# A change to a kernel

A Trainium2 kernel in raw Bass. Each change is traced through the code before it is run; then its result is given, and at the end why.

## The inputs

From the reference program:

~~~python
kernel_name = 'mk_gps_d1_gnn_r8_82fce6'
~~~

The reference program's inputs, by name, type and shape:

~~~text
x: float32 [6250, 256]
src: int32 [106250]
dst: int32 [106250]
edge_attr_16: float32 [106250, 16]
L0_gnn_W1: float32 [256, 256]
L0_gnn_att_src1: float32 [8, 32]
L0_gnn_att_dst1: float32 [8, 32]
L0_gnn_W_e1: float32 [16, 256]
L0_gnn_att_e1: float32 [8, 32]
L0_gnn_b1: float32 [256]
L0_gnn_W2: float32 [256, 256]
L0_gnn_att_src2: float32 [8, 32]
L0_gnn_att_dst2: float32 [8, 32]
L0_gnn_W_e2: float32 [16, 256]
L0_gnn_att_e2: float32 [8, 32]
L0_gnn_b2: float32 [256]
L0_mix_W_qkv: float32 [256, 768]
L0_mix_b_qkv: float32 [768]
L0_mix_W_out: float32 [256, 256]
L0_mix_b_out: float32 [256]
L0_ffn_router_w1: float32 [256, 128]
L0_ffn_router_b1: float32 [128]
L0_ffn_router_w2: float32 [128, 6]
L0_ffn_router_b2: float32 [6]
L0_ffn_expert_w1: float32 [6, 256, 256]
L0_ffn_expert_b1: float32 [6, 256]
L0_ffn_expert_w2: float32 [6, 256, 256]
L0_ffn_expert_b2: float32 [6, 256]
L0_ffn_expert_w3: float32 [6, 256, 256]
L0_ffn_expert_b3: float32 [6, 256]
~~~

## The kernel

This version passes the check below. Parts that the changes do not touch are left out, as marked.

~~~python
from contextlib import ExitStack
import numpy as np
import concourse.bass as bass
from concourse import mybir
F32 = mybir.dt.float32
BF16 = mybir.dt.bfloat16
I32 = mybir.dt.int32
U32 = mybir.dt.uint32
ALU = mybir.AluOpType
ACT = mybir.ActivationFunctionType
AX = mybir.AxisListType
P = 128
N = 6250
E = 106250
F = 256
H = 8
C = F // H
D_EDGE = 16
NEXP = 6
NB = 50
NP = NB * P
GT = P // H
NG = -(-E // (P * GT))
T = NG * GT
EP = T * P
ROW = F + H
WIN = P + 1
BIG = 1e38
# ... lines 29 to 35 stand in the diff
    nc.vector.bn_aggr(mv, stats)
def build(nc, x, src_t, dst_t, dst_g, first_row, last_row, edge_b, W1, as1, ad1, We1, ae1, b1, W2, as2, ad2, We2,
          ae2, b2, Wqkv, bqkv, Wout, bout, rw1, rb1, rw2, rb2, ew1, eb1, ew2, eb2, ew3, eb3, out):
    with ExitStack() as top:
        def sb(name, shape, dt=F32, ctx=top):
            return ctx.enter_context(nc.sbuf_tensor(name, shape, dt))
        def pb(name, shape, ctx):
            return ctx.enter_context(nc.psum_tensor(name, shape, F32))
        def sem(name, ctx):
            return ctx.enter_context(nc.semaphore(name))
        table = [nc.dram_tensor(f"table{l}", (NP, ROW), F32).ap() for l in range(2)]
        score_dst = [nc.dram_tensor(f"score_dst{l}", (H, NP), F32).ap() for l in range(2)]
        ident = sb("ident", [P, P])
        acc = sb("acc", [P, 2, NP])
        sep = sb("sep", [P, NG, P + 1], BF16)
        same = sb("same", [P, NG, P + 1], BF16)
        ends = sb("ends", [P, NG, 2, 3])
# ... lines 53 to 60 left out
        wext = sb("wext", [P, 2, 2, ROW])
        wdst = sb("wdst", [P, 2, 2, H])
        wedge = sb("wedge", [P, 2, H, H])
# ... lines 64 to 66 left out
        vw = sb("vw", [P, 2, F])
        bvw = sb("bvw", [P, F])
        kvw = sb("kvw", [P, 2, F])
        cst = sb("cst", [P, 4])
        prepare(nc, sb, pb, sem, locals())
        blocks(nc, sb, pb, sem, locals())
        for layer in range(2):
            edges(nc, sb, pb, sem, locals())
            join(nc, sb, pb, sem, locals())
            if layer == 0:
                second_table(nc, sb, pb, sem, locals())
        last(nc, sb, pb, sem, locals())
def prepare(nc, sb, pb, sem, v):
    ident, sep, same, ends = v["ident"], v["sep"], v["same"], v["ends"]
    src_sb, rel, islast, first_sb = v["src_sb"], v["rel"], v["islast"], v["first_sb"]
    row_iota, kmask, hsel = v["row_iota"], v["kmask"], v["hsel"]
    wext, wdst, wedge, gbias = v["wext"], v["wdst"], v["wedge"], v["gbias"]
    wq, bq, vw, bvw, cst = v["wq"], v["bq"], v["vw"], v["bvw"], v["cst"]
    with ExitStack() as ctx:
        def tmp(name, shape, dt=F32):
            return sb(name, shape, dt, ctx)
# ... lines 88 to 108 left out
        ones = tmp("ones", [P, P])
# ... lines 110 to 149 left out
        def _(sp):
            for to, of in loads:
                sp.dma_start(to, of).then_inc(s_in, 16)
        @block.gpsimd
        def _(pool):
# ... lines 155 to 161 left out
            nc.gpsimd.memset(ones[:], 1.0).then_inc(s_iota, 1)
        @block.vector
        def _(vec):
# ... lines 165 to 189 left out
            for l in range(2):
                for j, to in ((0, wext[:, :, l, F:ROW]), (1, wdst[:, :, l, :])):
# ... lines 192 to 194 left out
                    nc.vector.tensor_reduce(to, prod[:].rearrange("p a (h c) -> p a h c", c=C), AX.X, ALU.add)
                    vec.drain()
                nc.vector.tensor_tensor(prod[:, 0, :], we[:, l, :], att[:, 3 * l + 2, :], ALU.mult)
                vec.drain()
                nc.vector.tensor_reduce(we_h[:, l, :], prod[:, 0, :].rearrange("p (h c) -> p h c", c=C), AX.X, ALU.add)
                vec.drain()
                nc.vector.tensor_tensor(wedge[:, l], we_h[:, l, :].unsqueeze(1).broadcast_to((P, H, H)),
                                        bmask[:].unsqueeze(2).broadcast_to((P, H, H)), ALU.mult)
            nc.vector.tensor_reduce(means[:, 0:2], wq[:], AX.X, ALU.add)
            nc.vector.tensor_reduce(means[:, 2:3], bq[:], AX.X, ALU.add)
            vec.drain()
            nc.vector.tensor_single_scalar(means[:, 0:3], means[:, 0:3], 1.0 / F, ALU.mult)
            vec.drain()
            for a in range(2):
                nc.vector.tensor_scalar(wq[:, a, :], wq[:, a, :], means[:, a:a + 1], None, ALU.subtract)
            nc.vector.tensor_scalar(bq[:], bq[:], means[:, 2:3], None, ALU.subtract)
            for a in range(2):
                nc.vector.tensor_scalar(bvb[:, a, :], ones[:], bv[:, a:a + 1], None, ALU.mult)
# ... lines 213 to 216 left out
            nc.vector.tensor_copy(vw[:], mm0[:].rearrange("p (b f) -> p b f", b=2))
            nc.vector.tensor_tensor(bvw[:], mm1[:, 0:F], bo[:], ALU.add)
        @block.tensor
        def _(pe):
            pe.wait_ge(s_ready, 1)
            for b in range(2):
                for a in range(2):
                    last = nc.tensor.transpose(tp[:, b * F + a * P:b * F + a * P + P], wv[:, a, b * P:b * P + P], ident[:])
            last.then_inc(s_t, 1)
            pe.wait_ge(s_tc, 1)
            for a in range(2):
                for b in range(2):
                    nc.tensor.matmul(mm0[:, a * F:a * F + F], wvT[:, b, a * P:a * P + P], wo[:, b, :],
                                     start=(b == 0), stop=(b == 1))
            for b in range(2):
                last = nc.tensor.matmul(mm1[:, 0:F], bvb[:, b, :], wo[:, b, :], start=(b == 0), stop=(b == 1))
            last.then_inc(s_mm, 1)
def blocks(nc, sb, pb, sem, v):
    ident, acc, wext, wdst, cst = v["ident"], v["acc"], v["wext"], v["wdst"], v["cst"]
    vw, kvw, x = v["vw"], v["kvw"], v["x"]
    table, score_dst = v["table"][0], v["score_dst"][0]
    with ExitStack() as ctx:
        def tmp(name, shape, dt=F32):
            return sb(name, shape, dt, ctx)
        wk = tmp("wk", [P, 2, F])
        bk = tmp("bk", [P, F])
        kmean = tmp("kmean", [P, 3])
# ... lines 244 to 263 stand in the diff
        inode = tmp("inode", [P, NB], I32)
        ones = tmp("ones_b", [P, 1])
        norm = tmp("norm", [P, 2])
# ... lines 267 to 280 stand in the diff
        def _(sp):
            sp.dma_start(wk[:], v["Wqkv"][:, F:2 * F].rearrange("(a p) f -> p a f", p=P)).then_inc(s["w_in"], 16)
            sp.dma_start(bk[:], v["bqkv"].rearrange("(a f) -> a f", a=1)[:, F:2 * F].broadcast_to((P, F))).then_inc(s["w_in"], 16)
# ... lines 284 to 322 stand in the diff
            nc.vector.tensor_reduce(kmean[:, 0:2], wk[:], AX.X, ALU.add)
            nc.vector.tensor_reduce(kmean[:, 2:3], bk[:], AX.X, ALU.add)
            vec.drain()
            nc.vector.tensor_single_scalar(kmean[:], kmean[:], 1.0 / F, ALU.mult)
            vec.drain()
            for a in range(2):
# ... lines 329 to 359 stand in the diff
            nc.vector.sem_inc(s["fin"], 1)
            vec.wait_ge(s["finp"], 1)
            nc.vector.tensor_single_scalar(inv[:], inv[:], EPS_NORM, ALU.max)
            vec.drain()
            nc.vector.reciprocal(inv[:], inv[:])
            vec.drain()
            nc.vector.tensor_single_scalar(inv[:], inv[:], float(N) ** -0.5, ALU.mult)
            vec.drain()
            for a in range(2):
                op = nc.vector.tensor_scalar(kxs[:, a, :], ps_kx[a][:, 0:F + 1], inv[:, a:a + 1], None, ALU.mult)
            op.then_inc(s["fin"], 1)
# ... lines 371 to 485 stand in the diff
    ident, acc, sep, same, ends = v["ident"], v["acc"], v["sep"], v["same"], v["ends"]
    parts, src_sb, rel, islast = v["parts"], v["src_sb"], v["rel"], v["islast"]
    first_sb, row_iota, wedge = v["first_sb"], v["row_iota"], v["wedge"]
    table, score_dst = v["table"][layer], v["score_dst"][layer]
    with ExitStack() as ctx:
        def tmp(name, shape, dt=F32):
            return sb(f"e{layer}_{name}", shape, dt, ctx)
        idx = tmp("idx", [P, 2, GT], I32)
        rows = [tmp(f"rows{q}", [P, GT, ROW]) for q in range(2)]
        win = tmp("win", [P, 2, P])
        winT = tmp("winT", [P, 2, P])
        eattr = tmp("eattr", [P, 2, 2, P])
        hot = tmp("hot", [P, 2, GT, WIN])
        hotT = tmp("hotT", [P, 4, P])
        sepg = tmp("sepg", [P, P + 1], BF16)
        al = tmp("al", [P, P])
        lr = tmp("lr", [P, P])
# ... lines 503 to 510 left out
        ps_al = pb(f"e{layer}_ps_al", [P, 512], ctx)
        ps_pr = [pb(f"e{layer}_ps_pr{q}", [P, 512], ctx) for q in range(2)]
        ps_hot = pb(f"e{layer}_ps_hot", [P, 512], ctx)
        ps_sum = [pb(f"e{layer}_ps_sum{q}", [P, 2, F], ctx) for q in range(4)]
        names = ("idx", "rows0", "rows1", "win0", "win1", "eattr0", "eattr1", "hot", "winT", "winTc", "hotT", "hotTc",
                 "scores", "leaky", "turned", "less", "ex", "prob", "probT", "msg", "sum", "window", "taken")
# ... lines 517 to 522 left out
        def _(sp):
            first = [sp.alloc_register(f"e{layer}_sp{k}") for k in range(GT)]
            def fetch(g, q, h):
                sp.wait_ge(s["scores"], g + 1)
                plain(sp)
                sp.reg_load(first, first_sb[0:1, bass.ds(g * GT, GT)])
                for k in range(GT):
                    at = sp.snap(first[k], min_val=0, max_val=N)
                    sp.dma_start(win[H * k:H * k + H, q, :], score_dst[:, bass.ds(at, P)]).then_inc(s[f"win{q}"], 16)
                sp.dma_start(eattr[:, q], v["edge_b"][:, bass.ds(g * 2, 2), :]).then_inc(s[f"eattr{q}"], 16)
            with sp.Fori(0, NG // 2) as i:
# ... lines 534 to 536 left out
        def _(pool):
            pool.sem_inc(s_on, 1)
            def gather(g, q):
                pool.wait_ge(s["msg"], 16 * g + 1)
                plain(pool)
                if True:
                    nc.gpsimd.tensor_copy(idx[:, q, :], src_sb[:, bass.ds(g * GT, GT)]).then_inc(s["idx"], 1)
                for k in range(GT):
# ... lines 545 to 548 left out
                    nc.gpsimd.indirect_dma_start(
                        out=rows[q][:, k, :], out_offset=None, in_=table,
                        in_offset=bass.IndirectOffsetOnAxis(ap=idx[:, q, k:k + 1], axis=0)).then_inc(s[f"rows{q}"], 16)
# ... lines 552 to 555 left out
        def _(vec):
# ... lines 557 to 565 left out
            def message(g, q, k):
# ... lines 567 to 569 left out
                nc.vector.tensor_tensor(
                    msg[:, k % 4, :].rearrange("p (h c) -> p h c", c=C),
                    rows[q][:, k, 0:F].rearrange("p (h c) -> p h c", c=C),
                    ps_pr[q][:, H * k:H * k + H].unsqueeze(2).broadcast_to((P, H, C)), ALU.mult).then_inc(s["msg"], 1)
            def leaky(g, q, i):
                vec.wait_ge(s["scores"], g + 3)
                vec.wait_ge(s[f"rows{q}"], 256 * i + 256)
# ... lines 577 to 579 left out
                nc.vector.scalar_tensor_tensor(lr[:], al[:], 0.2, al[:], ALU.mult, ALU.max).then_inc(s["leaky"], 1)
            def highest(g):
                nc.vector.tensor_copy(sepg[:], sep[:, bass.ds(g, 1), :].rearrange("p a b -> p (a b)"))
                vec.drain()
                vec.wait_ge(s["turned"], g + 1)
                nc.vector.tensor_tensor_scan(peak[:], sepg[:, 0:P], ps_al[:, P:2 * P], -BIG, ALU.add, ALU.max)
                vec.drain()
            def less_highest(g):
                nc.vector.tensor_tensor_scan(seg[:, ::-1], sepg[:, 1:P + 1][:, ::-1], peak[:, ::-1], -BIG, ALU.add, ALU.max)
                vec.drain()
                nc.vector.tensor_tensor(less[:], ps_al[:, P:2 * P], seg[:], ALU.subtract).then_inc(s["less"], 1)
# ... lines 591 to 605 left out
            def probability(g):
                if not isinstance(g, int) or g > 0:
                    vec.wait_ge(s["probT"], g)
                nc.vector.tensor_tensor(prob[:], ex[:], seg[:], ALU.mult).then_inc(s["prob"], 1)
            def step(g, q, i, softmax=True, ahead=True):
                n, p = g + 1, 1 - q
                for k in range(GT):
                    message(g, q, k)
                    if softmax and k == 1:
                        one_hots(n, p, 3)
                    if ahead and k == 5:
                        one_hots(g + 2, q, 0)
                    if softmax and k == 6:
                        leaky(n, p, i if p == 1 else i + 1)
                    if softmax and k == 7:
                        highest(n)
                    if softmax and k == 8:
                        less_highest(n)
                    if ahead and k == 9:
                        one_hots(g + 2, q, 1)
                    if softmax and k == 10:
                        running(n)
                    if softmax and k == 11:
                        whole(n)
                    if softmax and k == 12:
                        inverse()
                    if softmax and k == 13:
                        probability(n)
                    if ahead and k == 14:
                        one_hots(g + 2, q, 2)
            vec.sem_inc(s["msg"], 32)
# ... lines 637 to 654 left out
        def _(act):
            first = [act.alloc_register(f"e{layer}_act{k}") for k in range(GT)]
            def win_copy(g):
                act.wait_ge(s["winT"], g + 1)
                act.wait_ge(s["scores"], g + 2)
                nc.scalar.activation(winT[:, 0, :], ps_al[:, 2 * P:3 * P], ACT.Copy).then_inc(s["winTc"], 1)
            def hot_copy(g, r):
                act.wait_ge(s["hotT"], 4 * g + r + 1)
                nc.scalar.activation(hotT[:], ps_hot[:].rearrange("p (k e) -> p k e", k=4), ACT.Copy).then_inc(s["hotTc"], 1)
# ... lines 664 to 666 left out
            def window(g, k, at):
# ... lines 668 to 670 left out
                nc.scalar.activation(acc[:, :, bass.ds(at[k], P)], ps_sum[k % 4][:, :, 0:P], ACT.Copy).then_inc(s["window"], 1)
                nc.scalar.activation(parts[:, bass.ds(g * GT + k, 1)].rearrange("p t a b -> p (t a) b"),
                                     ps_sum[k % 4][:, :, 0:P + 1:P], ACT.Copy).then_inc(s["taken"], 1)
            def step(g, q, softmax=True, ahead=True):
                act.reg_load(first, first_sb[0:1, bass.ds(g * GT, GT)])
                at = [act.snap(first[k], min_val=0, max_val=N) for k in range(GT)]
                for k in range(GT):
                    window(g, k, at)
                    if softmax and k == 1:
                        hot_copy(g + 1, 3)
                    if softmax and k == 8:
                        exps(g + 1)
                    if ahead and k == 8:
                        win_copy(g + 2)
                    if ahead and k in (5, 9, 14):
                        hot_copy(g + 2, {5: 0, 9: 1, 14: 2}[k])
            act.sem_inc(s["window"], 1)
            act.sem_inc(s["taken"], 4)
            act.sem_inc(s["ex"], 1)
# ... lines 690 to 702 left out
        def _(pe):
            def turn_win(g, q, i):
# ... lines 705 to 707 left out
                nc.tensor.transpose(ps_al[:, 2 * P:3 * P], win[:, q, :], ident[:]).then_inc(s["winT"], 1)
# ... lines 709 to 713 left out
            def scores(g, q, r, i):
                if r == 0:
                    pe.wait_ge(s["winTc"], g + 1)
                    pe.wait_ge(s[f"eattr{q}"], 16 * i + 16)
                    for a in range(2):
                        nc.tensor.matmul(ps_al[:, 64 * a:64 * a + 64], eattr[:, q, a, :],
                                         wedge[:, layer].rearrange("p b h -> p (b h)"), start=(a == 0), stop=False,
                                         skip_group_check=True)
# ... lines 722 to 728 left out
            def turn_alpha(g):
                pe.wait_ge(s["leaky"], g + 1)
                nc.tensor.transpose(ps_al[:, P:2 * P], lr[:], ident[:]).then_inc(s["turned"], 1)
            def turn_prob(g, q):
                pe.wait_ge(s["prob"], g + 1)
                nc.tensor.transpose(ps_pr[q][:, 0:P], prob[:], ident[:]).then_inc(s["probT"], 1)
# ... lines 735 to 741 left out
            def step(g, q, i, softmax=True, ahead=True):
                n, p, m, j = g + 1, 1 - q, g + 2, i + 1
                for k in range(GT):
                    total(g, q, k)
                    if softmax and k == 1:
                        turn_hot(n, p, 3)
                    if softmax and k == 2:
                        scores(n, p, 3, None)
                    if softmax and k == 6:
                        turn_alpha(n)
                    if ahead and k == 8:
                        turn_win(m, q, j)
                    if ahead and k in (9, 10, 15):
                        scores(m, q, {9: 0, 10: 1, 15: 2}[k], j)
                    if ahead and k in (5, 9, 14):
                        turn_hot(m, q, {5: 0, 9: 1, 14: 2}[k])
                    if softmax and k == 13:
                        turn_prob(n, p)
# ... lines 760 to 764 left out
            pe.sem_inc(s["sum"], 16)
            pe.sem_inc(s["scores"], 2)
# ... lines 767 to 775 left out
def join(nc, sb, pb, sem, v):
# ... lines 777 to 779 left out
    with ExitStack() as ctx:
        def tmp(name, shape, dt=F32):
            return sb(f"j{layer}_{name}", shape, dt, ctx)
# ... lines 783 to 800 left out
        def put_rows(eng, which):
            first = [eng.alloc_register(f"j{layer}_{which}_{k}") for k in range(8)]
# ... lines 803 to 834 left out
        def _(vec):
            for what in range(3):
                nc.vector.tensor_tensor(picked[:, what].rearrange("p k g e -> p k (g e)"),
                                        ends[:, :, :, what].rearrange("p g e -> p (g e)").unsqueeze(1).broadcast_to((P, GT, 2 * NG)),
                                        kmask[:].unsqueeze(2).broadcast_to((P, GT, 2 * NG)), ALU.mult).then_inc(s_picked, 1)
# ... lines 840 to 854 left out
            for half in range(2):
# ... lines 856 to 862 left out
                nc.vector.tensor_tensor(b[:], mx[:], b[:], ALU.subtract).then_inc(s_w, 1)
# ... lines 864 to 889 left out
            vec.sem_inc(s_total, 1)
            put_rows(vec, 0)
def second_table(nc, sb, pb, sem, v):
    acc, wext, wdst, gbias = v["acc"], v["wext"], v["wdst"], v["gbias"]
    table, score_dst = v["table"][1], v["score_dst"][1]
    with ExitStack() as ctx:
        hT = sb("h2T", [P, 2, 2, P], F32, ctx)
        row = sb("row2", [P, 2, ROW], F32, ctx)
        sd = sb("sd2", [H, NP], F32, ctx)
        ps_row = [pb(f"ps2_row{q}", [P, 512], ctx) for q in range(2)]
        ps_sd = [pb(f"ps2_sd{q}", [P, 512], ctx) for q in range(2)]
        s_h, s_row, s_rowc, s_sdc, s_sd, s_on = (sem("t2_" + n, ctx) for n in ("h", "row", "rowc", "sdc", "sd", "on"))
# ... lines 902 to 904 left out
        def _(act):
            act.sem_inc(s_on, 1)
            with act.Fori(0, NB // 2) as i:
                for q in range(2):
# ... lines 909 to 911 left out
                    for a in range(2):
                        op = nc.scalar.activation(hT[:, q, a, :], acc[:, a, bass.ds(at * P, P)], ACT.Relu, bias=gbias[:, 0, a:a + 1])
                    op.then_inc(s_h, 1)
        @block.tensor
        def _(pe):
            pe.sem_inc(s_row, 2)
            with pe.Fori(0, NB // 2) as i:
                for q in range(2):
# ... lines 920 to 923 left out
                    for a in range(2):
                        nc.tensor.matmul(ps_row[q][:, 0:ROW], hT[:, q, a, :], wext[:, a, 1, :], start=(a == 0), stop=(a == 1))
                    for a in range(2):
                        op = nc.tensor.matmul(ps_sd[q][0:H, 0:P], wdst[:, a, 1, :], hT[:, q, a, :], start=(a == 0), stop=(a == 1))
                    op.then_inc(s_row, 1)
        @block.vector
        def _(vec):
            vec.sem_inc(s_rowc, 2)
            vec.sem_inc(s_sdc, 2)
            def rows(at, q, i):
                vec.wait_ge(s_row, at + 3)
                if i is not None:
                    vec.wait_ge(s_out[q], 16 * i)
                nc.vector.tensor_copy(row[:, q, :], ps_row[q][:, 0:ROW]).then_inc(s_rowc, 1)
                nc.vector.tensor_copy(sd[:, bass.ds(at * P, P)], ps_sd[q][0:H, 0:P]).then_inc(s_sdc, 1)
            rows(0, 0, None)
            rows(1, 1, None)
            with vec.Fori(1, NB // 2) as i:
                for q in range(2):
                    rows(2 * i + q, q, i)
        @block.sync
        def _(sp):
            with sp.Fori(0, NB // 2) as i:
                for q in range(2):
                    sp.wait_ge(s_rowc, 2 * i + q + 3)
                    sp.dma_start(table[bass.ds((2 * i + q) * P, P), :], row[:, q, :]).then_inc(s_out[q], 16)
            sp.wait_ge(s_sdc, NB + 2)
            sp.dma_start(score_dst, sd[:]).then_inc(s_sd, 16)
            sp.wait_ge(s_sd, 16)
            for q in range(2):
                sp.wait_ge(s_out[q], 16 * (NB // 2))
def last(nc, sb, pb, sem, v):
# ... lines 956 to 962 stand in the diff
        ew = tmp("ew", [P, 3, NEXP, 2, F])
        eb = tmp("eb", [P, 2, NEXP, 2])
        eb3 = tmp("eb3", [NEXP, F])
        rw1 = tmp("rw1", [P, 2, P])
        rb1 = tmp("rb1", [P, 1])
        rw2 = tmp("rw2", [P, NEXP])
        rb2 = tmp("rb2", [P, NEXP])
        xb = tmp("xb", [P, 2, 2, F])
        xn = tmp("xn", [P, 2, F])
        base = tmp("base", [P, 2, F])
        stats = tmp("stats", [P, 2, 6])
        mv = tmp("mv", [P, 2, 2])
        eps = tmp("eps", [P, 2])
        rstd = tmp("rstd", [P, 2])
        xnT = tmp("xnT", [P, 2, CH])
        qc = tmp("qc", [P, 2, F])
        q2 = tmp("q2", [P, 2, F])
# ... lines 980 to 982 left out
        q2T = tmp("q2T", [P, 2, CH])
        gT = tmp("gT", [P, 2, CH])
        x2 = tmp("x2", [P, 2, 2, F])
        yn = tmp("yn", [P, 2, F])
        yT = tmp("yT", [P, 2, 2, CH])
        rhT = tmp("rhT", [P, CH])
# ... lines 989 to 996 left out
        gateT = tmp("gateT", [NEXP, CH])
        h1 = tmp("h1", [P, 2, CH])
        h2 = tmp("h2", [P, 2, CH])
        res = tmp("res", [P, 2, 2, F])
        ps_t, ps_q, ps_m, ps_r, ps_h1, ps_h2, ps_o0, ps_o1 = (
            pb("l_ps_" + n, [P, 512], ctx) for n in ("t", "q", "m", "r", "h1", "h2", "o0", "o1"))
        ps_o = [ps_o0, ps_o1]
        names = ("w_in", "x0", "x1", "out0", "out1", "eps", "rstd", "xn", "t", "tc", "g", "q", "qc", "qs", "qss", "qsr", "q2n",
# ... lines 1005 to 1020 left out
        def _(sp):
            sp.dma_start(xb[:, 0], x[0:CH, :].rearrange("(b p) f -> p b f", p=P)).then_inc(s["x0"], 16)
            for to, of in loads:
                sp.dma_start(to, of).then_inc(s["w_in"], 16)
            def store(n, q, i):
                sp.wait_ge(s["oc"], NEXP * n + NEXP + 2)
                sp.dma_start(out[bass.ds(n * CH, CH), :].rearrange("(b p) f -> p b f", p=P), res[:, q]).then_inc(s[f"out{q}"], 16)
            def fetch(n, q):
                sp.wait_ge(s["base"], n)
                sp.dma_start(xb[:, q], x[bass.ds(n * CH, CH), :].rearrange("(b p) f -> p b f", p=P)).then_inc(s[f"x{q}"], 16)
# ... lines 1031 to 1035 left out
            sp.wait_ge(s["out0"], 16 * (NCH // 2 + 1))
            sp.wait_ge(s["out1"], 16 * (NCH // 2))
        @block.gpsimd
        def _(pool):
            pool.sem_inc(s_on, 1)
            def power(o, i_, e, wait, at, done):
                pool.wait_ge(s[wait], at)
                nc.gpsimd.tensor_tensor(o, i_, cst[:, e:e + 1].broadcast_to((P, 2)), ALU.pow).then_inc(s[done], 1)
            def both(n, q):
                power(rstd[:], eps[:], 0, "eps", n + 1, "rstd")
                pool.wait_ge(s["xn"], n + 1)
# ... lines 1047 to 1053 left out
            pool.sem_inc(s["base"], 1)
# ... lines 1055 to 1059 left out
        def _(vec):
            def norm(src, to, n, e, r, done):
# ... lines 1062 to 1067 left out
                nc.vector.tensor_single_scalar(eps[:], mv[:, :, 1], LN_EPS, ALU.add).then_inc(s[e], 1)
# ... lines 1069 to 1076 left out
            def f1a(n):
                vec.wait_ge(s["q"], n + 1)
                nc.vector.tensor_tensor(qc[:], ps_q[:].rearrange("p (b f) -> p b f", b=2),
                                        bq[:].unsqueeze(1).broadcast_to((P, 2, F)), ALU.add).then_inc(s["qc"], 1)
# ... lines 1081 to 1108 left out
            def f3(n, q):
# ... lines 1110 to 1130 left out
                nc.vector.tensor_tensor(small[:, :, 3], top8[:, :, 1], top8[:, :, 0], ALU.subtract).then_inc(s["gap"], 1)
# ... lines 1132 to 1146 left out
                nc.vector.tensor_tensor(gate[:, q], gate[:, q], gate2[:], ALU.add).then_inc(s["gate"], 1)
# ... lines 1148 to 1163 left out
            def step(n, q, i, more=True):
                m, p = n + 1, 1 - q
                f3(n, q)
                if more:
                    f0(m, p, i if q == 0 else i + 1)
                f4(n, q, None if isinstance(n, int) and n < 2 else i)
                for e in range(NEXP):
                    expert(n, q, e)
                    if more and e == 1:
                        f1a(m)
                        f1b(m)
                    if more and e == 3:
                        f2(m, p)
            nc.vector.memset(prob[:, :, NEXP:8], -1.0)
            vec.sem_inc(s["x2"], 1)
            vec.sem_inc(s["oc"], 2)
            vec.wait_ge(s["w_in"], 16 * len(loads))
# ... lines 1181 to 1191 left out
        def _(act):
            def turned(n, k, to):
                act.wait_ge(s["t"], 3 * n + k + 1)
                nc.scalar.activation(to, ps_t[:].rearrange("p (a m) -> p a m", a=2), ACT.Copy).then_inc(s["tc"], 1)
# ... lines 1196 to 1207 left out
            def g3(n):
                act.wait_ge(s["rh"], n + 1)
                nc.scalar.activation(rhT[:], ps_r[:, 0:CH], ACT.Relu, bias=rb1[:]).then_inc(s["rhc"], 1)
# ... lines 1211 to 1216 left out
            def g5(n):
                act.wait_ge(s["gateT"], n + 1)
                nc.scalar.activation(gateT[:], ps_r[0:NEXP, 0:CH], ACT.Copy).then_inc(s["gateTc"], 1)
# ... lines 1220 to 1226 left out
            def step(n, q, more=True):
                for e in range(NEXP):
                    hidden(n, e, 1, ps_h2, h2, "h2")
                    if e == 0:
                        g4a(n)
                    if more and e == 1:
                        g0(n + 1)
                    if more and e == 2:
                        turned(n + 1, 0, xnT[:])
                    if e + 1 < NEXP:
                        hidden(n, e + 1, 0, ps_h1, h1, "h1")
                    if e == 0:
                        g4b(n)
                    if e == 1:
                        g5(n)
                    if more and e == 2:
                        g1(n + 1)
                    if more and e == 3:
                        turned(n + 1, 1, q2T[:])
                    if more and e == 4:
                        turned(n + 1, 2, yT[:, 1 - q])
                if more:
                    hidden(n + 1, 0, 0, ps_h1, h1, "h1")
                    g3(n + 1)
            act.wait_ge(s["w_in"], 16 * len(loads))
# ... lines 1252 to 1263 left out
        def _(pe):
            def turn(of, name=None, at=None):
# ... lines 1266 to 1269 left out
            def p0(n):
                pe.wait_ge(s["xn"], n + 1)
# ... lines 1272 to 1326 left out
            def first(n, q, e):
# ... lines 1328 to 1336 left out
            def second(n, e):
# ... lines 1338 to 1351 left out
            def step(n, q, more=True):
                for e in range(NEXP):
                    second(n, e)
                    if e == 0:
                        p3(n)
                    if more and e == 2:
                        p0(n + 1)
                    if more and e == 3:
                        conv(n + 1)
                    if e + 1 < NEXP:
                        first(n, q, e + 1)
                    elif more:
                        first(n + 1, 1 - q, 0)
                    if e == 1:
                        p4(n, q)
                    if more and e == 2:
                        p1(n + 1)
                    if more and e == 3:
                        turn_q2(n + 1)
                    third(n, e)
                    if e == 1:
                        p5(n)
                    if more and e == 3:
                        mix(n + 1)
                    if more and e == 4:
                        turn_y(n + 1)
                if more:
                    router(n + 1, 1 - q)
            pe.sem_inc(s["tc"], 1)
            pe.sem_inc(s["o"], 1)
            pe.wait_ge(s["w_in"], 16 * len(loads))
# ... lines 1383 to 1430 left out
~~~

## The check

Each version is built for the chip and then run in the instruction-level simulator with its race detector on. The run must end, and the outputs must be finite and agree with the reference within bounds. A version can fail by a data race, a semaphore race, a deadlock, NaN or inf, wrong values, a read of memory that it has not written, or a refusal by the build. The simulator fills memory that was never written with NaN and refuses most reads of bytes that still belong to an earlier tile.

## Change 1, to the kernel above

~~~diff
--- before.py
+++ after.py
@@ -29,7 +29,8 @@
 LN_EPS = 1e-5
 EPS_DIV = 1e-7
 EPS_NORM = 1e-12
-NCH = NB // 2
+CH = 2 * P
+NCH = NP // CH
 def ln_stats(nc, vec, x, stats, mv):
     nc.vector.bn_stats(stats, x)
     vec.drain()
@@ -244,20 +245,20 @@
         wvo = tmp("wvo", [P, 2, F])
         bvwk = tmp("bvwk", [1, F])
         bv2 = tmp("bv2", [P, 2])
-        xb = tmp("xb", [P, 2, F])
-        xn = tmp("xn", [P, 2, F + 1])
+        xb = tmp("xb", [P, 2, 2, F])
+        xn = tmp("xn", [P, 2, 2, F + 1])
         stats = tmp("stats", [P, 2, 6])
         mv = tmp("mv", [P, 2, 2])
         rstd = tmp("rstd", [P, 2])
         epsb = tmp("epsb", [P, 2])
-        xnT = tmp("xnT", [P, 2, 2, P])
-        hT = tmp("hT", [P, 2, 2, P])
-        row = tmp("row", [P, 2, ROW])
+        xnT = tmp("xnT", [P, 2, 2 * P])
+        hT = tmp("hT", [P, 2, 2 * P])
+        row = tmp("row", [P, 2, 2, ROW])
         sd = tmp("sd", [H, NP])
         kc = tmp("kc", [P, 2, F])
         k2 = tmp("k2", [P, 2, F])
-        k2r = tmp("k2r", [P, 2, F])
-        k4 = tmp("k4", [P, 2, F])
+        k2r = tmp("k2r", [P, 2, 2, F])
+        k4 = tmp("k4", [P, 2, 2, F])
         k2s = tmp("k2s", [P, 2])
         inv = tmp("inv", [P, 2])
         nmask = tmp("nmask", [P, NB])
@@ -267,14 +268,14 @@
         kxs = tmp("kxs", [P, 2, F + 1])
         kxT = tmp("kxT", [P, 2, F])
         ksT = tmp("ksT", [1, F])
-        turn = [pb(f"turn{s}", [P, 512], ctx) for s in range(2)]
-        ps_row = pb("ps_row", [P, 512], ctx)
+        turn = pb("turn", [P, 512], ctx)
+        ps_row = [pb(f"ps_row{b}", [P, 512], ctx) for b in range(2)]
         ps_sd = pb("ps_sd", [P, 512], ctx)
         ps_k = pb("ps_k", [P, 512], ctx)
         ps_kx = [pb(f"ps_kx{a}", [P, 512], ctx) for a in range(2)]
         ps_end = pb("ps_end", [P, 512], ctx)
-        names = ("w_in", "x0", "x1", "xfree", "mv", "rstd", "xn", "turned", "copied", "row", "rowc", "sd", "sdc", "k", "kc",
-                 "k2", "k2r", "kx", "out0", "out1", "setup", "fin", "fins", "finp", "sdout", "mask")
+        names = ("w_in", "x0", "x1", "mv", "rstd", "xn", "turned", "copied", "row", "rowc", "k", "kc", "k2", "k2r",
+                 "kx", "out0", "out1", "setup", "fin", "fins", "finp", "sdout", "mask")
         s = {n: sem("blk_" + n, ctx) for n in names}
         block = ctx.enter_context(nc.Block())
         @block.sync
@@ -284,39 +285,29 @@
             for a in range(2):
                 sp.dma_start(bv2[:, a:a + 1], v["bqkv"].rearrange("(a p b) -> a p b", p=P, b=1)[4 + a]).then_inc(s["w_in"], 16)
             sp.dma_start(wvo[:], v["Wout"].rearrange("(a p) f -> p a f", p=P)).then_inc(s["w_in"], 16)
-            with sp.Fori(0, NB // 2) as i:
-                for q in range(2):
-                    sp.wait_ge(s["xn"], 2 * i + q + 1)
-                    sp.dma_start(xb[:, q, :], x[bass.ds((2 * i + q) * P, P), :]).then_inc(s[f"x{q}"], 16)
-            sp.wait_ge(s["sdc"], NB + 1)
+            def fetch(n, q):
+                sp.wait_ge(s["xn"], n + 1)
+                sp.dma_start(xb[:, q], x[bass.ds(n * CH, CH), :].rearrange("(b p) f -> p b f", p=P)).then_inc(s[f"x{q}"], 16)
+            with sp.Fori(0, NCH // 2) as i:
+                fetch(2 * i, 0)
+                fetch(2 * i + 1, 1)
+            fetch(NCH - 1, 0)
+            sp.wait_ge(s["rowc"], NCH)
             sp.dma_start(score_dst, sd[:]).then_inc(s["sdout"], 16)
             sp.wait_ge(s["sdout"], 16)
         @block.gpsimd
         def _(pool):
             nc.gpsimd.iota(inode[:], pattern=[[P, NB]], base=0, channel_multiplier=1).then_inc(s["mask"], 1)
-            with pool.Fori(0, NB // 2) as i:
-                for q in range(2):
-                    pool.wait_ge(s["mv"], 2 * i + q + 1)
-                    nc.gpsimd.tensor_tensor(rstd[:, q:q + 1], epsb[:, q:q + 1], cst[:, 0:1], ALU.pow).then_inc(s["rstd"], 1)
+            with pool.Fori(0, NCH) as n:
+                pool.wait_ge(s["mv"], n + 1)
+                nc.gpsimd.tensor_tensor(rstd[:], epsb[:], cst[:, 0:1].broadcast_to((P, 2)), ALU.pow).then_inc(s["rstd"], 1)
             pool.wait_ge(s["fin"], 1)
             nc.gpsimd.tensor_tensor(inv[:], norm[:], cst[:, 1:2].broadcast_to((P, 2)), ALU.pow).then_inc(s["finp"], 1)
-        def normalise(vec, n, q):
-            vec.wait_ge(s[f"x{q}"], 16 * (n // 2 + 1) if isinstance(n, int) else 16 * (n[0] + 1))
-            at = n if isinstance(n, int) else 2 * n[0] + n[1]
-            nc.vector.bn_stats(stats[:, q, :], xb[:, q, :])
-            vec.drain()
-            nc.vector.bn_aggr(mv[:, q, :], stats[:, q, :])
-            vec.drain()
-            nc.vector.tensor_single_scalar(epsb[:, q:q + 1], mv[:, q, 1:2], LN_EPS, ALU.add).then_inc(s["mv"], 1)
-            vec.wait_ge(s["rstd"], at + 1)
-            vec.wait_ge(s["kx"], at + 1)
-            nc.vector.tensor_scalar(xn[:, q, 0:F], xb[:, q, :], mv[:, q, 0:1], rstd[:, q:q + 1], ALU.subtract,
-                                    ALU.mult).then_inc(s["xn"], 1)
         @block.vector
         def _(vec):
             vec.sem_inc(s["xn"], 2)
             nc.vector.memset(ones[:], 1.0)
-            nc.vector.memset(xn[:, :, F:F + 1], 1.0)
+            nc.vector.memset(xn[:, :, :, F:F + 1], 1.0)
             vec.wait_ge(s["mask"], 1)
             nc.vector.tensor_single_scalar(nmask[:], inode[:], N, ALU.is_lt)
             vec.wait_ge(s["w_in"], 80)
@@ -329,31 +320,55 @@
                 nc.vector.tensor_scalar(wk[:, a, :], wk[:, a, :], kmean[:, a:a + 1], None, ALU.subtract)
             nc.vector.tensor_scalar(bk[:], bk[:], kmean[:, 2:3], None, ALU.subtract).then_inc(s["setup"], 1)
             vec.wait_ge(s["setup"], 1)
-            def keys(at, q):
-                vec.wait_ge(s["k"], at + 3)
-                vec.wait_ge(s["k2"], at + 1)
-                nc.vector.tensor_tensor(kc[:, q, :], ps_k[:, 0:F], bk[:], ALU.add).then_inc(s["kc"], 1)
-                vec.wait_ge(s["k2"], at + 2)
-                nc.vector.tensor_single_scalar(inv[:, q:q + 1], k2s[:, q:q + 1], EPS_DIV, ALU.add)
-                vec.drain()
-                nc.vector.reciprocal(inv[:, q:q + 1], inv[:, q:q + 1])
-                vec.drain()
-                nc.vector.tensor_tensor(inv[:, q:q + 1], inv[:, q:q + 1], nmask[:, bass.ds(at, 1)], ALU.mult)
-                vec.drain()
-                vec.wait_ge(s["kx"], at + 1)
-                nc.vector.tensor_scalar(k2r[:, q, :], k2[:, q, :], inv[:, q:q + 1], None, ALU.mult)
-                vec.drain()
-                nc.vector.tensor_tensor(k4[:, q, :], k2r[:, q, :], k2r[:, q, :], ALU.mult).then_inc(s["k2r"], 1)
-            normalise(vec, 0, 0)
-            with vec.Fori(0, NB // 2 - 1) as i:
-                normalise(vec, (i, 1), 1)
-                keys(2 * i, 0)
-                normalise(vec, (i + 1, 0), 0)
-                keys(2 * i + 1, 1)
-            normalise(vec, NB - 1, 1)
-            keys(NB - 2, 0)
-            keys(NB - 1, 1)
-            vec.wait_ge(s["kx"], NB + 2)
+            def moments(q, h):
+                vec.wait_ge(s[f"x{q}"], 16 * h + 16)
+                for b in range(2):
+                    nc.vector.bn_stats(stats[:, b, :], xb[:, q, b, :])
+                vec.drain()
+                for b in range(2):
+                    nc.vector.bn_aggr(mv[:, b, :], stats[:, b, :])
+                vec.drain()
+                nc.vector.tensor_single_scalar(epsb[:], mv[:, :, 1], LN_EPS, ALU.add).then_inc(s["mv"], 1)
+            def normalise(n, q):
+                vec.wait_ge(s["rstd"], n + 1)
+                vec.wait_ge(s["kx"], n + 1)
+                for b in range(2):
+                    op = nc.vector.tensor_scalar(xn[:, q, b, 0:F], xb[:, q, b, :], mv[:, b, 0:1], rstd[:, b:b + 1],
+                                                 ALU.subtract, ALU.mult)
+                op.then_inc(s["xn"], 1)
+            def centre(n):
+                vec.wait_ge(s["k"], n + 1)
+                nc.vector.tensor_tensor(kc[:], ps_k[:].rearrange("p (b f) -> p b f", b=2),
+                                        bk[:].unsqueeze(1).broadcast_to((P, 2, F)), ALU.add).then_inc(s["kc"], 1)
+            def keys(n, q):
+                vec.wait_ge(s["k2"], n + 1)
+                nc.vector.tensor_single_scalar(inv[:], k2s[:], EPS_DIV, ALU.add)
+                vec.drain()
+                nc.vector.reciprocal(inv[:], inv[:])
+                vec.drain()
+                nc.vector.tensor_tensor(inv[:], inv[:], nmask[:, bass.ds(2 * n, 2)], ALU.mult)
+                vec.drain()
+                vec.wait_ge(s["kx"], n + 1)
+                for b in range(2):
+                    nc.vector.tensor_scalar(k2r[:, q, b, :], k2[:, b, :], inv[:, b:b + 1], None, ALU.mult)
+                vec.drain()
+                nc.vector.tensor_tensor(k4[:, q], k2r[:, q], k2r[:, q], ALU.mult).then_inc(s["k2r"], 1)
+            def step(n, q, h, more=True):
+                centre(n)
+                if more:
+                    moments(1 - q, h + q)
+                keys(n, q)
+                if more:
+                    normalise(n + 1, 1 - q)
+            moments(0, 0)
+            normalise(0, 0)
+            step(0, 0, 0)
+            with vec.Fori(0, NCH // 2 - 1) as i:
+                step(2 * i + 1, 1, i)
+                step(2 * i + 2, 0, i + 1)
+            step(NCH - 2, 1, NCH // 2 - 1)
+            step(NCH - 1, 0, NCH // 2, more=False)
+            vec.wait_ge(s["kx"], NCH + 2)
             for a in range(2):
                 nc.vector.tensor_copy(norm[:, a:a + 1], ps_kx[a][:, F + 1:F + 2])
             vec.drain()
@@ -371,115 +386,122 @@
             vec.wait_ge(s["fins"], 1)
             nc.vector.tensor_copy(kxT[:], ps_end[:].rearrange("p (b c) -> p b c", b=2))
             nc.vector.tensor_copy(ksT[:], ps_k[0:1, 0:F])
-            nc.vector.tensor_copy(bvwk[:], ps_row[0:1, 0:F]).then_inc(s["fin"], 1)
+            nc.vector.tensor_copy(bvwk[:], ps_row[0][0:1, 0:F]).then_inc(s["fin"], 1)
             vec.wait_ge(s["fins"], 2)
-            nc.vector.tensor_copy(kvw[:], turn[0][:].rearrange("p (a f) -> p a f", a=2))
+            nc.vector.tensor_copy(kvw[:], turn[:].rearrange("p (a f) -> p a f", a=2))
         @block.scalar
         def _(act):
-            def copies(at, q):
-                act.wait_ge(s["turned"], at + 1)
-                act.wait_ge(s["k"], at + 1)
-                view = turn[q][:, 0:F].rearrange("p (a n) -> p a n", a=2)
-                nc.scalar.activation(xnT[:, q], view, ACT.Copy)
-                nc.scalar.activation(hT[:, q], view, ACT.Relu).then_inc(s["copied"], 1)
-            def rows(at, q, i):
-                act.wait_ge(s["row"], at + 1)
-                if i is not None:
-                    act.wait_ge(s[f"out{q}"], 16 * i)
-                nc.scalar.activation(row[:, q, :], ps_row[:, 0:ROW], ACT.Copy).then_inc(s["rowc"], 1)
-                act.wait_ge(s["rowc"], at + 1)
-                act.dma_start(table[bass.ds(at * P, P), :], row[:, q, :]).then_inc(s[f"out{q}"], 16)
-                act.wait_ge(s["k"], at + 3)
+            def copies(n):
+                act.wait_ge(s["turned"], n + 1)
+                act.wait_ge(s["row"], n + 1)
+                view = turn[:].rearrange("p (a n) -> p a n", a=2)
+                nc.scalar.activation(xnT[:], view, ACT.Copy)
+                nc.scalar.activation(hT[:], view, ACT.Relu).then_inc(s["copied"], 1)
+            def squares(n):
+                act.wait_ge(s["kc"], n + 1)
+                act.wait_ge(s["k2r"], n + 1)
+                for b in range(2):
+                    op = nc.scalar.activation(k2[:, b, :], kc[:, b, :], ACT.Square, accum_out=k2s[:, b:b + 1])
+                op.then_inc(s["k2"], 1)
+            def rows(n, q, h):
+                act.wait_ge(s["row"], n + 2)
+                if not isinstance(h, int) or h > 0:
+                    act.wait_ge(s[f"out{q}"], 16 * h)
                 act.wait_ge(s["setup"], 1)
-                nc.scalar.activation(sd[:, bass.ds(at * P, P)], ps_sd[0:H, 0:P], ACT.Copy).then_inc(s["sdc"], 1)
-                act.wait_ge(s["kc"], at + 1)
-                act.wait_ge(s["kx"], at + 1)
-                nc.scalar.activation(k2[:, q, :], kc[:, q, :], ACT.Square, accum_out=k2s[:, q:q + 1]).then_inc(s["k2"], 1)
-            act.sem_inc(s["sdc"], 1)
-            act.sem_inc(s["k2"], 1)
-            copies(0, 0)
-            copies(1, 1)
-            rows(0, 0, None)
-            copies(2, 0)
-            rows(1, 1, None)
-            with act.Fori(1, NB // 2 - 1) as i:
-                for q in range(2):
-                    copies(2 * i + q + 1, 1 - q)
-                    rows(2 * i + q, q, i)
-            copies(NB - 1, 1)
-            rows(NB - 2, 0, NB // 2 - 1)
-            rows(NB - 1, 1, NB // 2 - 1)
-            for q in range(2):
-                act.wait_ge(s[f"out{q}"], 16 * (NB // 2))
+                for b in range(2):
+                    nc.scalar.activation(row[:, q, b, :], ps_row[b][:, 0:ROW], ACT.Copy)
+                nc.scalar.activation(sd[:, bass.ds(n * CH, CH)], ps_sd[0:H, 0:CH], ACT.Copy).then_inc(s["rowc"], 1)
+                act.wait_ge(s["rowc"], n + 1)
+                act.dma_start(table[bass.ds(n * CH, CH), :].rearrange("(b p) f -> p b f", p=P), row[:, q]
+                              ).then_inc(s[f"out{q}"], 16)
+            def step(n, q, h, more=True):
+                squares(n)
+                rows(n, q, h)
+                if more:
+                    copies(n + 1)
+            act.sem_inc(s["k2r"], 1)
+            copies(0)
+            step(0, 0, 0)
+            with act.Fori(0, NCH // 2 - 1) as i:
+                step(2 * i + 1, 1, i)
+                step(2 * i + 2, 0, i + 1)
+            step(NCH - 2, 1, NCH // 2 - 1)
+            step(NCH - 1, 0, NCH // 2, more=False)
+            act.wait_ge(s["out0"], 16 * (NCH // 2 + 1))
+            act.wait_ge(s["out1"], 16 * (NCH // 2))
         @block.tensor
         def _(pe):
-            def turns(at, q):
-                pe.wait_ge(s["xn"], at + 3)
-                pe.wait_ge(s["copied"], at)
+            def turns(n, q):
+                pe.wait_ge(s["xn"], n + 3)
+                if not isinstance(n, int) or n > 0:
+                    pe.wait_ge(s["copied"], n)
                 for a in range(2):
-                    op = nc.tensor.transpose(turn[q][:, a * P:a * P + P], xn[:, q, a * P:a * P + P], ident[:])
+                    for b in range(2):
+                        op = nc.tensor.transpose(turn[:, a * CH + b * P:a * CH + b * P + P], xn[:, q, b, a * P:a * P + P], ident[:])
                 op.then_inc(s["turned"], 1)
-            def products(at, q, first=False):
-                pe.wait_ge(s["copied"], at + 1)
-                if not first:
-                    pe.wait_ge(s["rowc"], at)
+            def key_products(n):
+                pe.wait_ge(s["copied"], n + 1)
+                if not isinstance(n, int) or n > 0:
+                    pe.wait_ge(s["kc"], n)
+                for b in range(2):
+                    for a in range(2):
+                        op = nc.tensor.matmul(ps_k[:, b * F:b * F + F], xnT[:, a, b * P:b * P + P], wk[:, a, :],
+                                              start=(a == 0), stop=(a == 1))
+                op.then_inc(s["k"], 1)
+            def row_products(n):
+                if not isinstance(n, int) or n > 0:
+                    pe.wait_ge(s["rowc"], n)
+                for b in range(2):
+                    for a in range(2):
+                        nc.tensor.matmul(ps_row[b][:, 0:ROW], hT[:, a, b * P:b * P + P], wext[:, a, 0, :], start=(a == 0), stop=(a == 1))
                 for a in range(2):
-                    op = nc.tensor.matmul(ps_row[:, 0:ROW], hT[:, q, a, :], wext[:, a, 0, :], start=(a == 0), stop=(a == 1))
+                    op = nc.tensor.matmul(ps_sd[0:H, 0:CH], wdst[:, a, 0, :], hT[:, a, :], start=(a == 0), stop=(a == 1))
                 op.then_inc(s["row"], 1)
-                pe.wait_ge(s["sdc"], at + 1)
-                for a in range(2):
-                    nc.tensor.matmul(ps_sd[0:H, 0:P], wdst[:, a, 0, :], hT[:, q, a, :], start=(a == 0), stop=(a == 1))
-                if not first:
-                    pe.wait_ge(s["kc"], at)
-                for a in range(2):
-                    op = nc.tensor.matmul(ps_k[:, 0:F], xnT[:, q, a, :], wk[:, a, :], start=(a == 0), stop=(a == 1))
-                op.then_inc(s["k"], 1)
-            def sums(at, q, first=False, end=False):
-                pe.wait_ge(s["k2r"], at + 1)
-                for a in range(2):
-                    nc.tensor.matmul(ps_kx[a][:, 0:F + 1], k2r[:, q, a * P:a * P + P], xn[:, q, :], start=first, stop=end,
-                                     skip_group_check=True)
-                    op = nc.tensor.matmul(ps_kx[a][:, F + 1:F + 2], k4[:, q, a * P:a * P + P], ones[:], start=False,
-                                          stop=end, skip_group_check=True)
+            def sums(n, q, first=False, end=False):
+                pe.wait_ge(s["k2r"], n + 2)
+                for b in range(2):
+                    for a in range(2):
+                        nc.tensor.matmul(ps_kx[a][:, 0:F + 1], k2r[:, q, b, a * P:a * P + P], xn[:, q, b, :],
+                                         start=first and b == 0, stop=end and b == 1, skip_group_check=True)
+                        op = nc.tensor.matmul(ps_kx[a][:, F + 1:F + 2], k4[:, q, b, a * P:a * P + P], ones[:], start=False,
+                                              stop=end and b == 1, skip_group_check=True)
                 op.then_inc(s["kx"], 1)
+            def step(n, q, more=True, second=False):
+                key_products(n)
+                row_products(n)
+                if not isinstance(n, int) or n > 0:
+                    sums(n - 1, 1 - q, first=second)
+                if more:
+                    turns(n + 1, 1 - q)
             pe.sem_inc(s["kx"], 2)
-            pe.sem_inc(s["k"], 2)
+            pe.sem_inc(s["row"], 1)
             pe.wait_ge(s["setup"], 1)
-            pe.wait_ge(s["xn"], 3)
-            for a in range(2):
-                op = nc.tensor.transpose(turn[0][:, a * P:a * P + P], xn[:, 0, a * P:a * P + P], ident[:])
-            op.then_inc(s["turned"], 1)
-            products(0, 0, first=True)
-            turns(1, 1)
-            sums(0, 0, first=True)
-            products(1, 1)
-            turns(2, 0)
-            sums(1, 1)
-            with pe.Fori(1, NB // 2 - 1) as i:
-                for q in range(2):
-                    products(2 * i + q, q)
-                    turns(2 * i + q + 1, 1 - q)
-                    sums(2 * i + q, q)
-            products(NB - 2, 0)
-            turns(NB - 1, 1)
-            sums(NB - 2, 0)
-            products(NB - 1, 1)
-            sums(NB - 1, 1, end=True)
+            turns(0, 0)
+            step(0, 0)
+            step(1, 1, second=True)
+            step(2, 0)
+            with pe.Fori(1, NCH // 2 - 1) as i:
+                step(2 * i + 1, 1)
+                step(2 * i + 2, 0)
+            step(NCH - 2, 1)
+            step(NCH - 1, 0, more=False)
+            sums(NCH - 1, 0, end=True)
             pe.wait_ge(s["fin"], 2)
+            pe.wait_ge(s["rowc"], NCH)
             for b in range(2):
                 for a in range(2):
                     nc.tensor.transpose(ps_end[:, b * F + a * P:b * F + a * P + P], kxs[:, a, b * P:b * P + P], ident[:])
             for a in range(2):
                 nc.tensor.transpose(ps_k[0:1, a * P:a * P + P], kxs[:, a, F:F + 1], ident[:])
             for b in range(2):
-                op = nc.tensor.matmul(ps_row[0:1, 0:F], bv2[:, b:b + 1], wvo[:, b, :], start=(b == 0), stop=(b == 1))
+                op = nc.tensor.matmul(ps_row[0][0:1, 0:F], bv2[:, b:b + 1], wvo[:, b, :], start=(b == 0), stop=(b == 1))
             op.then_inc(s["fins"], 1)
             pe.wait_ge(s["fin"], 3)
             for a in range(2):
                 for b in range(2):
-                    nc.tensor.matmul(turn[0][:, a * F:a * F + F], kxT[:, b, a * P:a * P + P], vw[:, b, :],
+                    nc.tensor.matmul(turn[:, a * F:a * F + F], kxT[:, b, a * P:a * P + P], vw[:, b, :],
                                      start=(b == 0), stop=False)
-                op = nc.tensor.matmul(turn[0][:, a * F:a * F + F], ksT[:, a * P:a * P + P], bvwk[:], start=False, stop=True)
+                op = nc.tensor.matmul(turn[:, a * F:a * F + F], ksT[:, a * P:a * P + P], bvwk[:], start=False, stop=True)
             op.then_inc(s["fins"], 1)
 def edges(nc, sb, pb, sem, v):
     layer = v["layer"]
@@ -956,7 +978,6 @@
     ident, acc, gbias, cst = v["ident"], v["acc"], v["gbias"], v["cst"]
     wq, bq, vw, bvw, kvw, row_iota = v["wq"], v["bq"], v["vw"], v["bvw"], v["kvw"], v["row_iota"]
     x, out = v["x"], v["out"]
-    CH = 2 * P
     with ExitStack() as ctx:
         def tmp(name, shape, dt=F32):
             return sb("l_" + name, shape, dt, ctx)
~~~

### Trace

1. Diff in order.
 - Constants: `CH = 2 * P` = 256 and `NCH = NP // CH` = 25 at module level.
 - Tiles: `xb`, `xn`, `row`, `k2r`, `k4` gain a block axis. `xnT`, `hT` become single [P, 2, 256] buffers.
 - PSUM: `turn` one bank, `ps_row` two. Semaphores `xfree`, `sd`, `sdc` go.
 - Sync: `fetch` of 256 rows; `score_dst` now waits on `rowc`.
 - Pool: one `pow` over two columns per n. Old `normalise` removed.
 - Vector: `moments`, `normalise`, `centre`, `keys`, `step`.
 - Scalar: `copies`, `squares`, `rows`, `step`; `act.sem_inc(s["k2r"], 1)`.
 - Tensor: `turns`, `key_products`, `row_products`, `sums`, `step`; initial incs on `kx` (2) and `row` (1); an extra `rowc` wait before the tail.
 - `last`: local `CH` removed.

2. Names. NP = 6400, so 6400 // 256 = 25, and the old `NB // 2` was also 25. `last` finds `CH` at module level with the same value. The whole body of `blocks` is visible, and no use of `sdc`, `sd` or `xfree` as a semaphore name remains.

3. Space. PSUM: turn 1, ps_row 2, ps_sd 1, ps_k 1, ps_kx 2, ps_end 1 = 8 banks, exactly the eight the Trainium skill's PSUM page gives. SBUF growth per partition: xb 2048, xn 2056, row 2112, k2r 2048, k4 2048 = 10312 bytes. The blocks scope comes to about 66 KB with `sd` at 25600. The persistent tiles printed (acc 51200, sep and same 13416 each, and so on) plus a plausible size for the hidden ones come near 120 KB. That is well under 208 KiB, though some declarations are left out, so no exact total can be formed.

4. Loads. `fetch(n, q)` waits `xn` >= n+1. The initial value is 2, so n = 0 and 1 go at once; n = 2 needs 3, which is `normalise(0)` done, the last reader of xb slot 0. The loop runs i = 0..11, covering n = 0..23, then `fetch(24, 0)`. Vector waits `16 * h + 16`: `moments(0,0)` 16; step 0 calls `moments(1, 0)` 16 on x1; step 1 calls `moments(0, 1)` 32 for n = 2; i = 10 gives n = 21 then 22, with `moments(0, 11)` 192 and `moments(1, 11)` 192; step 23 calls `moments(0, 12)` 208 = 13 even loads. All match, and no two loads share a semaphore in flight, since the second waits on a consumer of the first.

5. Do the single `mv`, `epsb`, `rstd` race? `normalise(n)` reads mv and rstd; then `centre(n)`; then `moments(n+1)` writes stats, drains, writes mv, drains, writes epsb. Pool's read of epsb for n ended before `wait_ge(s["rstd"], n + 1)`. Pool writes rstd for n+1 only after `mv` >= n+2, which is past two drains that follow `normalise(n)`. The read-after-write chain stats, mv, epsb is closed by those drains, which also cover mv as a pointer scalar in `normalise`. The pool `pow` has a [P, 2] output with a broadcast exponent, SBUF only, so it is legal.

6. `xn` reuse. `normalise(n)` waits `kx` >= n+1. From 2, that is n-1 sums, so `sums(n-2)` is complete, and `turns(n-2)` precedes it on TensorE, whose matmuls complete in program order. The ones column is set by `memset(xn[:, :, :, F:F + 1], 1.0)` before any normalise and lies outside `0:F`.

7. Transposes. `turns(n)` waits `xn` >= n+3 (normalise n done) and `copied` >= n. Columns are `a*CH + b*P`, up to 512: one full bank. `view` splits a by 256, matching `xnT[:, a, b*P:...]`. Could `copies(n)` overwrite xnT or hT under a matmul? It waits `row` >= n+1; with 1 initially, `row_products(n-1)` is complete and `key_products(n-1)` precedes it. For n = 0 the initial value admits it, and `turned` >= 1 orders the data.

8. `ps_k`: `key_products(n)` waits `kc` >= n, so `centre(n-1)` has read it. Two groups in one bank run one after the other, so the second start clears bits of a group already finished. `centre` has one PSUM input and a broadcast SBUF input, both [P, 2, 256]. `kc` has a single copy: `centre(n)` comes after `keys(n-1)`, which waited `k2` >= n, hence `squares(n-1)` is done.

9. `k2`/`k2s` single. `squares(n)` waits `k2r` >= n+1; with 1 from ScalarE, that is `keys(n-1)` finished. Is this semaphore, incremented by two engines, a race? VectorE's first increment needs `k2` >= 1, produced by `squares(0)`, which ScalarE issues after its own `sem_inc` and a wait for 1. The increments are therefore in one order, and TensorE's `sums(0)` wait for 2 needs both. No other set of increments can meet it.

10. `k2r`, `k4`: `keys(n)` waits `kx` >= n+1 before writing slot q, so `sums(n-2)` has read it. `inv` is rewritten only after the drain that follows its last read. `nmask[:, bass.ds(2 * n, 2)]` reaches columns 48 and 49, and inode j*128+p equals n*256+b*128+p.

11. Rows. `row_products(n)` waits `rowc` >= n; `rows(n)` waits `row` >= n+2. `rowc` is attached to the third activation, the sd copy. ScalarE is strict FIFO, so both row copies precede it, and the same engine waits `rowc` >= n+1 before its DMA. Slot reuse: n = 1 at i = 0 waits 0; n = 2 waits out0 16; n = 21 waits 160; n = 22 waits 176; n = 23 waits 176; n = 24 waits 192. Earlier stores in each slot count exactly 0, 1, 10, 11, 11, 12. The final waits are 208 and 192. `sd` columns cover 0..6399, and sync waits `rowc` 25.

12. Sums. Step 1 calls `sums(0, 0, first=True)`. At b = 0 the start clears each ps_kx bank, and the F+1 column then meets a clear bit and overwrites; at b = 1 both add. TensorE steps are 0, 1, 2, then 3..22, 23, 24, and `sums(24)`. `kx` ends at 27 = `NCH + 2`.

13. Deadlock. Trip n: key_products needs copies(n); centre, squares and keys follow; sums(n-1) needs keys(n-1), already past; `normalise(n+1)` needs kx n+2, which is sums(n-1), issued before `turns(n+1)`. `copies(n+1)` follows `rows(n)`, needing row n+2, issued earlier by TensorE. At n = 0, kx 2 admits `normalise(1)`. There is no cycle. At the end step 24 skips turns, moments and copies on all three engines.

14. Tail. Before writing `ps_row[0]` TensorE waits `rowc` 25; `ps_k` is free by `fin` 2, after `centre(24)`; `turn` is free because `key_products(24)` waited `copied` 25. `inv` passes to pool through `fin`, after VectorE's last `keys`.

15. Weighing: every single-buffered tile has a closing wait, and all counts agree at the first, middle and last trips. The riskiest new access is the overwrite of single `xnT`/`hT`, closed by `act.wait_ge(s["row"], n + 1)`; next comes the shared `k2r`, closed by its order through `k2`. A pass is expected; the residue of doubt lies in the unseen SBUF declarations.

Verdict before the run: it passes the check (chance of passing: 91 in 100).

### Result

The version passed the check.

## Why change 1 passed

A near version failed with a data race:

~~~text
PsumBankConflict: PSUM bank conflict (core 0): PE WRITE(ps_row0) and the earlier Activation READ(ps_row0) both use PSUM bank 1, partitions 0-31, and nothing orders them: the earlier instruction is Activation instruction #197 and engine PE is only synchronized with Activation instructions through #196.
Prior Instruction I-595 : ACT Activation wait:S[blk_setup]>=1 out=[dt.float32@row_set:[[1056, 128], [1, 264]]] in=[dt.float32@ps_row0_set:[[512, 128], [1, 264]], 0, 1, 0] func=ActivationFunctionType.Copy 
[cut]
~~~

From that version to this one:

~~~diff
--- before.py
+++ after.py
@@ -488,4 +488,5 @@
             sums(NCH - 1, 0, end=True)
             pe.wait_ge(s["fin"], 2)
+            pe.wait_ge(s["rowc"], NCH)
             for b in range(2):
                 for a in range(2):
~~~

The place most easily broken is the tail's reuse of `ps_row[0]`. Two matmuls in TensorE's tail write `ps_row[0][0:1, 0:F]`, while ScalarE's `rows(24)` may still have to copy `ps_row[0]` into `row`.

`pe.wait_ge(s["fin"], 2)` does not cover that copy. VectorE reaches it through `kx`, and through `k2`, which ScalarE raises in `squares(24)`. In ScalarE's `step`, `squares(n)` stands before `rows(n, q, h)`, so `fin` 2 can arrive while `rows(24)` is unfinished.

The near version lacks only `pe.wait_ge(s["rowc"], NCH)`. Its message names a PE write of `ps_row0` against the earlier Activation read I-595 and says PE is synchronized only through #196, one instruction before #197. The read's shape (264 columns) and its wait on `blk_setup` match the first copy in `rows`; that it belongs to n = 24 and that #196 is the last `squares` activation is likely.

With the line, PE waits for 25. `rowc` rises once per chunk, on the `sd` copy that follows both row copies in ScalarE's order, so all reads of the bank are done. ScalarE needs nothing from the tail to get there, so no cycle arises.

The deciding rule, from the message and the Trainium skill's PSUM page, is that two engines must be ordered on the same bank and quadrant.

The trace in hindsight. The forecast was right. Step 14 decided it: "Before writing `ps_row[0]` TensorE waits `rowc` 25", backed by step 11, where `rowc` sits on the third activation. Step 15 ranked the `xnT`/`hT` overwrite as riskiest; the near run shows that the tail wait was a real necessity, yet step 14 gave it only one clause and did not say why `fin` 2 falls short. Step 3 rested on left-out declarations and a guessed 120 KB; the pass settles that the build finds room. It also settles for the checker the doubts over `k2r` raised by two engines and over the single `xnT` and `hT`. It settles nothing about the chip.

To carry over. When a pipelined loop is reordered and its tail reuses a PSUM bank, check that the tail's wait covers the last reader of that bank itself, not merely an earlier instruction on the reader's engine.
